# A change to a kernel

A Trainium2 kernel in raw Bass. Each change is traced through the code before it is run; then its result is given, and at the end why.

## The inputs

From the reference program:

~~~python
kernel_name = 'mk_adj_resnorm_d1_adj_r2_4f5836'
_drawn_inputs = setup_inputs
def setup_inputs(seed: int=0):
    np.random.seed(seed)
    _w = jnp.asarray
    def _rec_inputs():
        import jax
        import jax.numpy as jnp
        _gk = jax.random.key(seed)
        x = -0.0005207 + 1.001 * jax.random.normal(jax.random.fold_in(_gk, 1), (4096, 128), jnp.float32)
        _a = jax.random.bernoulli(jax.random.fold_in(_gk, 2), 0.000976562, (4096, 4096))
        _a = jnp.logical_or(_a, jnp.swapaxes(_a, -1, -2))
        _a = jnp.logical_or(_a, jnp.eye(4096, dtype=bool))
        adj = _a.astype(jnp.int32)
        return (x, adj)
    x, adj = _rec_inputs()
    def _L0_gnn_setup():
        import math
        import jax, jax.numpy as jnp
        import numpy as np
        N = 4096
        F_IN = 128
        F_OUT = 128
        key = jax.random.key(seed)
        ks = jax.random.split(key, 9)
        s = 1.0 / math.sqrt(F_IN)
        return {'x': jax.random.normal(ks[0], (N, F_IN), dtype=jnp.float32), 'adj': jax.random.randint(ks[1], (N, N), 0, 2, dtype=jnp.int32), 'Wq': jax.random.uniform(ks[2], (F_OUT, F_IN), jnp.float32, -s, s), 'bq': jax.random.uniform(ks[3], (F_OUT,), jnp.float32, -s, s), 'Wk': jax.random.uniform(ks[4], (F_OUT, F_IN), jnp.float32, -s, s), 'bk': jax.random.uniform(ks[5], (F_OUT,), jnp.float32, -s, s), 'Wv': jax.random.uniform(ks[6], (F_OUT, F_IN), jnp.float32, -s, s), 'bv': jax.random.uniform(ks[7], (F_OUT,), jnp.float32, -s, s)}
    _L0_gnn_all = _L0_gnn_setup()
    _L0_gnn_in = {k: v for k, v in _L0_gnn_all.items() if k in ('Wq', 'bq', 'Wk', 'bk', 'Wv', 'bv')}
    del _L0_gnn_all
    return {'x': x, 'adj': adj, 'L0_gnn_Wq': _L0_gnn_in['Wq'], 'L0_gnn_bq': _L0_gnn_in['bq'], 'L0_gnn_Wk': _L0_gnn_in['Wk'], 'L0_gnn_bk': _L0_gnn_in['bk'], 'L0_gnn_Wv': _L0_gnn_in['Wv'], 'L0_gnn_bv': _L0_gnn_in['bv']}
def setup_inputs(seed=0):
    import zlib
    import numpy as np
    out = dict(_drawn_inputs(seed))
    spreads = {}
    factors = {'L0_gnn_bq': 8.0, 'L0_gnn_bk': 8.0}
    for name, (base, spread) in spreads.items():
        noise = np.random.default_rng([zlib.crc32(name.encode()), seed]).standard_normal(out[name].shape)
        drawn = base * np.exp(spread * noise) if base else spread * noise
        out[name] = jnp.asarray(drawn.astype(out[name].dtype))
    for name, factor in factors.items():
        out[name] = (out[name] * factor).astype(out[name].dtype)
    return out
~~~

## The kernel

This version passes the check below. Lines that stand in the diff are not repeated here, as marked.

~~~python
import math
from contextlib import ExitStack
import concourse.bass as bass
from concourse import mybir
ALU = mybir.AluOpType
ACT = mybir.ActivationFunctionType
AX_X = mybir.AxisListType.X
F32 = mybir.dt.float32
F16 = mybir.dt.float16
I32 = mybir.dt.int32
P = 128
STEPS = 8
BANK = 512
PIECE = 2 * BANK
MASKED = -9000000000000000.0
EPS = 1e-5
LOG_P_SCALE = 15.0 * math.log(2.0)
BY_DMA = 2
# ... lines 19 to 26 stand in the diff
    PIECES = N // PIECE
    BLOCKS = BANK // P
    SCALE = float(D) ** -0.5
    VW = 2 * D + 2
    assert D == P and N == STEPS * BANK and TILES % 2 == 0
    with ExitStack() as ctx:
        def sb(name, shape, dt):
            return ctx.enter_context(nc.sbuf_tensor(name, shape, dt))
        def psum(name, shape):
            return ctx.enter_context(nc.psum_tensor(name, shape, F32))
        def sem(name):
            return ctx.enter_context(nc.semaphore(name))
        ps_scores = [psum(f"ps_scores{n}", [P, PIECE]) for n in range(2)]
        ps_t = [psum(f"ps_t{n}", [P, BANK]) for n in range(2)]
        ps_out = [psum(f"ps_out{n}", [P, BANK]) for n in range(2)]
        x_rows = sb("x_rows", [P, TILES, D], F32)
        x_t = sb("x_t", [P, N], F32)
        w_rows = sb("w_rows", [P, 3, D], F32)
        w_t = sb("w_t", [P, 3, D], F32)
        b_cols = sb("b_cols", [P, 2], F32)
        bv_rows = sb("bv_rows", [P, D], F32)
        ident = sb("ident", [P, P], F32)
        q_hi = sb("q_hi", [P, N], F16)
        q_lo = sb("q_lo", [P, N], F16)
        k_hi = sb("k_hi", [P, N], F16)
        k_lo = sb("k_lo", [P, N], F16)
        v_parts = sb("v_parts", [P, TILES, VW], F16)
        v_sb = sb("v_sb", [P, 2, BLOCKS, D], F32)
        adj_sb = [sb(f"adj{n}", [P, N], I32) for n in range(2)]
        mask_sb = [a[:, :].bitcast(F32) for a in adj_sb]
        s_sb = [sb(f"scores{n}", [P, N], F32) for n in range(2)]
        max_parts = sb("max_parts", [P, 2, PIECES], F32)
        neg_max = sb("neg_max", [P, 2], F32)
        p_hi = sb("p_hi", [P, PE_GROUPS, BANK], F16)
        p_lo = sb("p_lo", [P, PE_GROUPS, BANK], F16)
        p_rows = [sb(f"p_rows{c}", [P, 2 * PIECE], F16) for c in range(BY_DMA)]
# ... lines 63 to 86 stand in the diff
        bv_in = sem("bv_in")
        x_in = [sem(f"x_in{n}") for n in range(4)]
        consts_set = sem("consts_set")
        ident_set = sem("ident_set")
        wt_ready = sem("wt_ready")
        wt_copied = sem("wt_copied")
        xt_ready = sem("xt_ready")
        xt_copied = sem("xt_copied")
        proj_ready = sem("proj_ready")
        proj_hi = sem("proj_hi")
        proj_lo = sem("proj_lo")
        v_ready = sem("v_ready")
        v_copied = sem("v_copied")
        v_lo = sem("v_lo")
        adj_in = [[sem(f"adj_in{n}_{c}") for c in range(PIECES)] for n in range(2)]
        mask_ready = sem("mask_ready")
        scores_ready = sem("scores_ready")
        masked_ready = sem("masked_ready")
        max_found = sem("max_found")
        max_ready = sem("max_ready")
        exp_done = sem("exp_done")
        pt_ready = sem("pt_ready")
# ... lines 109 to 126 stand in the diff
        out_tiled = out.rearrange("(t p) d -> t p d", p=P)
        XQ = TILES // 4
        def ps_xt(g):
            return ps_scores[g // 2 % 2][:, g % 2 * BANK:(g % 2 + 1) * BANK]
        ps_proj = ps_t + ps_out
        proj = [("q", 0, 3)] + [("k", g, g % 4) for g in range(STEPS)]
        AHEAD = len(proj)
        proj += [("q", g, g % 2) for g in range(1, STEPS)]
        def q_at(t):
            return [AHEAD + t - 4] if 0 <= t - 4 < STEPS - 1 else []
        def v_at(t):
            return [t - 1] if 0 <= t - 1 < STEPS else []
        def user_before(n):
            return max([m + 1 for m in range(n) if proj[m][2] == proj[n][2]], default=0)
        def last_user(bank):
            return 1 + max(n for n, p in enumerate(proj) if p[2] == bank)
        def ps_v(g):
            return ps_out[g % 2]
        def pv_count(i, g):
            return STEPS * i + PV_ORDER.index(g) + 1
        def exp_count(i, c):
            return PIECES * i + EXP_ORDER.index(c) + 1
        block = ctx.enter_context(nc.Block())
        @block.sync
        def _(sp):
            for n in range(4):
                if n == 1:
                    sp.dma_start(w_rows[:, 1, :], wk).then_inc(w_in, 16)
                    sp.dma_start(w_rows[:, 0, :], wq).then_inc(w_in, 16)
                    sp.dma_start(w_rows[:, 2, :], wv).then_inc(w_in, 16)
                sp.dma_start(x_rows[:, n * XQ:(n + 1) * XQ, :], x_tiled[:, n * XQ:(n + 1) * XQ, :]).then_inc(x_in[n], 16)
            def load(i, slot):
                for c in range(PIECES):
# ... lines 160 to 166 stand in the diff
                sp.sem_inc(turn_begun, 1)
                sp.dma_start_transpose(p_turned[c][s][:, :, :], p_rows[c][:, :]).then_inc(turned[c], 16)
            def period(p, n, turns_c1=True, stores=True, turns_c0=True):
                if turns_c1:
                    turn(p - 2, n, 1)
                if stores:
                    store(p - 4, n)
                if turns_c0:
                    turn(p - 1, 1 - n, 0)
            load(0, 0)
            load(1, 1)
            period(1, 1, turns_c1=False, stores=False)
            period(2, 0, stores=False)
            period(3, 1, stores=False)
            with sp.Fori(2, TILES // 2) as pair:
                for n in range(2):
                    period(2 * pair + n, n)
            period(TILES, 0)
            period(TILES + 1, 1, turns_c0=False)
            for i in range(TILES - 2, TILES):
                store(i, i % 2)
            for n in range(2):
                sp.wait_ge(stored[n], 16 * (TILES // 2))
# ... lines 190 to 263 stand in the diff
            act.dma_start(b_cols[:, 1:2], bk.rearrange("(p a) -> p a", a=1)).then_inc(b_in, 16)
            act.dma_start(bv_rows[:, :], bv.rearrange("(a d) -> a d", a=1).to_broadcast([P, D])).then_inc(bv_in, 16)
            def copy_x(g):
                act.wait_ge(xt_ready, g + 1)
                nc.scalar.activation(x_t[:, g * BANK:(g + 1) * BANK], ps_xt(g), ACT.Copy).then_inc(xt_copied, 1)
            def high_of_projection(n):
                which, g, bank = proj[n]
                cols = slice(g * BANK, (g + 1) * BANK)
                act.wait_ge(proj_ready, n + 1)
                if which == "k":
                    ins = nc.scalar.activation(k_hi[:, cols], ps_proj[bank][:, :], ACT.Identity, bias=b_cols[:, 1:2])
                else:
                    ins = nc.scalar.activation(q_hi[:, cols], ps_proj[bank][:, :], ACT.Identity, bias=b_cols[:, 0:1])
                ins.then_inc(proj_hi, 1)
            def copy_v(g):
                act.wait_ge(v_ready, g + 1)
                if g >= 2:
                    act.wait_ge(v_lo, g - 1)
                v = ps_v(g)[:, :].rearrange("p (b d) -> p b d", d=D)
                nc.scalar.activation(v_sb[:, g % 2], v, ACT.Copy).then_inc(v_copied, 1)
                nc.scalar.activation(v_parts[:, g * BLOCKS:(g + 1) * BLOCKS, D:2 * D], v, ACT.Copy).then_inc(v_copied, 1)
            copy_x(0)
            copy_x(1)
            act.wait_ge(wt_ready, 1)
            nc.scalar.activation(w_t[:, :, :], ps_t[0][:, 0:3 * D].rearrange("p (n d) -> p n d", d=D), ACT.Copy).then_inc(wt_copied, 1)
            act.wait_ge(b_in, 16 * 2)
            for g in range(2, STEPS + 2):
                if g < STEPS:
                    copy_x(g)
                if g == 2:
                    high_of_projection(0)
                high_of_projection(g - 1)
            def exp_piece(i, s, c):
                if c == EXP_ORDER[0]:
                    act.wait_ge(max_ready, i + 1)
                cols = slice(c * PIECE, (c + 1) * PIECE)
                nc.scalar.activation(s_sb[s][:, cols], s_sb[s][:, cols], ACT.Exp,
                                     bias=neg_max[:, s:s + 1]).then_inc(exp_done, 1)
            def high_part(i, g, first):
                act.wait_ge(pt_ready, PE_GROUPS * i + g - PE_GROUPS + 1)
                if not first:
                    act.wait_ge(pv_done, pv_count(i - 1, g))
                nc.scalar.activation(p_hi[:, g - PE_GROUPS, :], ps_t[g % 2][:, :], ACT.Copy).then_inc(phi_ready, 1)
            def high_rows(i, s, c, first):
                act.wait_ge(exp_done, exp_count(i, c))
                if not first:
                    act.wait_ge(turned[c], 16 * i)
                nc.scalar.activation(p_rows[c][:, 0:PIECE], s_sb[s][:, c * PIECE:(c + 1) * PIECE], ACT.Copy).then_inc(rows_hi, 1)
            def load_piece(i, slot, c):
# ... lines 313 to 334 stand in the diff
                        for g in v_at(STEPS * p + j):
                            copy_v(g)
                        for m in q_at(STEPS * p + j):
                            high_of_projection(m)
                    if j == 0 and loads_end:
                        load_piece(p + 1, 1 - n, 2)
                    if j == 2 and loads_end:
                        load_piece(p + 1, 1 - n, 3)
                    if j == 4 and loads_begin:
# ... lines 344 to 372 stand in the diff
            period(0, 0, has_1=False, has_2=False, has_3=False, warm=False, loads_end=False)
            period(1, 1, has_2=False, has_3=False, warm=False)
            period(2, 0, has_3=False, warm=False)
            period(3, 1)
            with act.Fori(2, TILES // 2 - 1) as pair:
                for n in range(2):
                    period(2 * pair + n, n)
            period(TILES - 2, 0, loads_begin=False)
            period(TILES - 1, 1, loads_end=False, loads_begin=False)
            period(TILES, 0, loads_end=False, loads_begin=False)
            period(TILES + 1, 1, has_1=False, loads_end=False, loads_begin=False)
            period(TILES + 2, 0, has_1=False, has_2=False, loads_end=False, loads_begin=False)
        @block.vector
        def _(dve):
            def low_of_projection(n):
                which, g, bank = proj[n]
                cols = slice(g * BANK, (g + 1) * BANK)
                dve.wait_ge(proj_hi, n + 1)
                if which == "k":
                    ins = nc.vector.scalar_tensor_tensor(out=k_lo[:, cols], in0=ps_proj[bank][:, :], scalar=b_cols[:, 1:2],
                                                         in1=k_hi[:, cols], op0=ALU.add, op1=ALU.subtract)
                else:
# ... lines 395 to 405 stand in the diff
                    if c < BY_DMA:
                        dve.wait_ge(rows_lo, BY_DMA * (i - 2) + c + 1)
                    else:
                        dve.wait_ge(pt_ready, PE_GROUPS * (i - 2) + 2 * (c - BY_DMA) + 2)
                dve.wait_ge(mask_ready, PIECES * i + c + 1)
                dve.wait_ge(scores_ready, PIECES * i + c + 1)
                dve.sem_inc(masking_begun, 1)
                nc.vector.tensor_tensor_reduce(out=s_sb[s][:, cols], in0=ps_scores[c % 2][:, :], in1=mask_sb[s][:, cols],
                                               scale=SCALE, scalar=-3.0e38, op0=ALU.add, op1=ALU.max,
                                               accum_out=max_parts[:, s, c:c + 1]).then_inc(masked_ready, 1)
            def row_max(i, s):
                dve.wait_ge(masked_ready, PIECES * (i + 1))
                nc.vector.tensor_reduce(max_raw[:, s:s + 1], max_parts[:, s, :], AX_X, ALU.max,
                                        negate=True).then_inc(max_found, 1)
                dve.wait_ge(max_found, i + 1)
                nc.vector.tensor_scalar(neg_max[:, s:s + 1], max_raw[:, s:s + 1], LOG_P_SCALE, None,
                                        ALU.add).then_inc(max_ready, 1)
            def low_part(i, g):
# ... lines 424 to 433 stand in the diff
                            low_of_projection(m)
                    if j == 1 and has_2:
                        low_part(p - 2, 6)
                    if j == 3 and has_2:
                        low_part(p - 2, 7)
                    if j == 5 and has_1:
# ... lines 440 to 466 stand in the diff
                which, g, bank = proj[n]
                if user_before(n):
                    pe.wait_ge(proj_lo, user_before(n))
                nc.tensor.matmul(ps_proj[bank][:, :], w_t[:, "qk".index(which), :], x_t[:, g * BANK:(g + 1) * BANK],
                                 start=True, stop=True).then_inc(proj_ready, 1)
            def project_v(g):
                if g < 2:
                    pe.wait_ge(proj_lo, last_user(2 + g))
                else:
                    pe.wait_ge(v_copied, 2 * g - 2)
                for b in range(BLOCKS):
                    t = g * BLOCKS + b
                    last = nc.tensor.matmul(ps_v(g)[:, b * D:(b + 1) * D], x_t[:, t * P:(t + 1) * P], w_t[:, 2, :],
                                            start=True, stop=True)
                last.then_inc(v_ready, 1)
            def transpose_x(g):
                if g % 2 == 0:
                    pe.wait_ge(x_in[g // 2], 16)
                if g >= 4:
                    pe.wait_ge(xt_copied, g - 3)
                for b in range(BLOCKS):
                    last = nc.tensor.transpose(ps_xt(g)[:, b * P:(b + 1) * P], x_rows[:, g * BLOCKS + b, :], ident[:, :])
                last.then_inc(xt_ready, 1)
            pe.wait_ge(ident_set, 1)
            transpose_x(0)
            transpose_x(1)
            pe.wait_ge(w_in, 16 * 3)
            for n in range(3):
                last = nc.tensor.transpose(ps_t[0][:, n * D:(n + 1) * D], w_rows[:, n, :], ident[:, :])
            last.then_inc(wt_ready, 1)
            for g in range(2, STEPS + 2):
                if g < STEPS:
                    transpose_x(g)
                if g == 2:
                    pe.wait_ge(wt_copied, 1)
                    pe.wait_ge(xt_copied, 1)
                    project(0)
                pe.wait_ge(xt_copied, g - 1)
                project(g - 1)
            def scores(i, j, first):
                c = j // 2
                place = ps_scores[c % 2][:, j % 2 * BANK:(j % 2 + 1) * BANK]
                cols = slice(j * BANK, (j + 1) * BANK)
                rows = bass.ds(i * P, P)
                if j % 2 == 0 and not (first and c < 2):
                    pe.wait_ge(masked_ready, PIECES * i + c - 1)
                if first:
                    pe.wait_ge(proj_lo, j + 2)
                nc.tensor.matmul(place, q_hi[:, rows], k_hi[:, cols], start=True, stop=False)
                nc.tensor.matmul(place, q_hi[:, rows], k_lo[:, cols], start=False, stop=False)
                last = nc.tensor.matmul(place, q_lo[:, rows], k_hi[:, cols], start=False, stop=True)
                if j % 2 == 1:
                    last.then_inc(scores_ready, 1)
            def transposes(i, s, g, first):
                pe.wait_ge(exp_done, exp_count(i, g // 2))
                if first and g < PE_GROUPS + 2:
                    pe.wait_ge(proj_lo, last_user(g % 2))
                else:
                    pe.wait_ge(plo_ready, PE_GROUPS * i + g - PE_GROUPS - 1)
                for b in range(BLOCKS):
                    k = g * BLOCKS + b
                    last = nc.tensor.transpose(ps_t[g % 2][:, b * P:(b + 1) * P], s_sb[s][:, k * P:(k + 1) * P], ident[:, :])
                last.then_inc(pt_ready, 1)
            def values(i, s, g, first):
                if g >= PE_GROUPS:
                    pe.wait_ge(plo_ready, PE_GROUPS * i + g - PE_GROUPS + 1)
# ... lines 533 to 539 stand in the diff
                for b in range(BLOCKS):
                    k = g * BLOCKS + b
                    if g >= PE_GROUPS:
                        high = p_hi[:, g - PE_GROUPS, b * P:(b + 1) * P]
                        low = p_lo[:, g - PE_GROUPS, b * P:(b + 1) * P]
                    else:
                        high = p_turned[g // 2][s][:, g % 2 * BLOCKS + b, :]
                        low = p_turned[g // 2][s][:, PIECE // P + g % 2 * BLOCKS + b, :]
                    nc.tensor.matmul(ps_out[s][:, 0:2 * D + 1], high, v_parts[:, k, 0:2 * D + 1],
                                     start=(g == PV_ORDER[0] and b == 0), stop=False)
                    last = nc.tensor.matmul(ps_out[s][:, D:2 * D + 1], low, v_parts[:, k, D:2 * D + 1],
                                            start=False, stop=(g == PV_ORDER[-1] and b == BLOCKS - 1))
                last.then_inc(pv_done, 1)
            def period(p, n, has_scores=True, has_1=True, has_2=True, warm=True):
                for j in range(STEPS):
                    if has_scores:
                        scores(p, j, not warm and p == 0)
                    if not warm:
                        for g in v_at(STEPS * p + j):
                            project_v(g)
                        for m in q_at(STEPS * p + j):
                            project(m)
                    if j == 0 and has_2:
                        transposes(p - 2, n, 6, False)
                    if j == 2 and has_2:
                        transposes(p - 2, n, 7, False)
                    if j == 4 and has_1:
                        transposes(p - 1, 1 - n, 4, not warm)
                    if j == 6 and has_1:
                        transposes(p - 1, 1 - n, 5, not warm)
                    if j < 7 and has_2:
                        values(p - 2, n, PV_ORDER[j + 1], False)
                    if j == 7 and has_1:
                        values(p - 1, 1 - n, PV_ORDER[0], not warm)
            period(0, 0, has_1=False, has_2=False, warm=False)
            period(1, 1, has_2=False, warm=False)
            pe.wait_ge(proj_lo, len(proj))
            pe.wait_ge(v_lo, STEPS)
            period(2, 0)
            period(3, 1)
            with pe.Fori(2, TILES // 2) as pair:
                for n in range(2):
                    period(2 * pair + n, n)
            period(TILES, 0, has_scores=False)
            period(TILES + 1, 1, has_scores=False, has_1=False)
_INS = ["x", "adj", "L0_gnn_Wq", "L0_gnn_bq", "L0_gnn_Wk", "L0_gnn_bk", "L0_gnn_Wv", "L0_gnn_bv"]
def kernel(**inputs):
    import numpy as _np
    import concourse.bacc as _bacc
    from concourse.bass_utils import run_bass_kernel_spmd as _run
    nc = _bacc.Bacc("TRN2", target_bir_lowering=False, num_devices=1)
    arrays, args = {}, []
    for name in _INS:
        a = _np.ascontiguousarray(inputs[name])
        arrays[f"in_{name}_dram"] = a
        args.append(nc.dram_tensor(f"in_{name}_dram", a.shape, mybir.dt.from_np(a.dtype), kind="ExternalInput").ap())
    out = nc.dram_tensor("out_0_dram", inputs["x"].shape, F32, kind="ExternalOutput").ap()
    attention_kernel(nc, *args, out)
    r = _run(nc, [arrays], core_ids=[0])
    return r.results[0]["out_0_dram"]
~~~

## The check

Each version is built for the chip and then run in the instruction-level simulator with its race detector on. The run must end, and the outputs must be finite and agree with the reference within bounds. A version can fail by a data race, a semaphore race, a deadlock, NaN or inf, wrong values, a read of memory that it has not written, or a refusal by the build. The simulator fills memory that was never written with NaN and refuses most reads of bytes that still belong to an earlier tile.

## Change 1, to the kernel above

~~~diff
--- before.py
+++ after.py
@@ -19,8 +19,9 @@
 PE_GROUPS = 4
 PV_ORDER = (4, 5, 0, 1, 6, 7, 2, 3)
 EXP_ORDER = (0, 2, 1, 3)
-POOL_OPS = 11
-HAS_ATT, HAS_Y, HAS_MEAN = 2, 5, 6
+ATT_OPS = 3
+FIN_OPS = 7
+HAS_NEG, HAS_RES, HAS_Y, HAS_STATS, HAS_VAR, HAS_VAR_EPS = 1, 2, 3, 4, 5, 6
 def attention_kernel(nc, x, adj, wq, bq, wk, bk, wv, bv, out):
     N, D = x.shape
     TILES = N // P
@@ -63,24 +64,17 @@
         p_turned = [[sb(f"p_turned{c}_{n}", [P, 2 * PIECE // P, P], F16) for n in range(2)] for c in range(BY_DMA)]
         max_raw = sb("max_raw", [P, 2], F32)
         recip = sb("recip", [P, 2], F32)
-        att2 = sb("att2", [P, 2, 2 * D], F32)
-        att_sum = sb("att_sum", [P, 2, D], F32)
+        att_part = sb("att_part", [P, 2, D], F32)
         att = sb("att", [P, 2, D], F32)
         neg = sb("neg", [P, 2, D], F32)
-        pos = sb("pos", [P, 2, D], F32)
         exp_neg = sb("exp_neg", [P, 2, D], F32)
         res = sb("res", [P, 2, D], F32)
         y = sb("y", [P, 2, D], F32)
-        act_junk = sb("act_junk", [P, D], F32)
-        y_sum = sb("y_sum", [P, 2], F32)
-        neg_mean = sb("neg_mean", [P, 2], F32)
-        sq_sum = sb("sq_sum", [P, 2], F32)
-        var = sb("var", [P, 2], F32)
+        halves = sb("halves", [P, 2, 6], F32)
+        moments = sb("moments", [P, 2, 2], F32)
         rstd = sb("rstd", [P, 2], F32)
-        stat_consts = sb("stat_consts", [P, 5], F32)
-        expm1 = sb("expm1", [P, 2, D], F32)
         var_eps = sb("var_eps", [P, 2], F32)
-        centred = sb("centred", [P, 2, D], F32)
+        half_power = sb("half_power", [P, 1], F32)
         y_out = sb("y_out", [P, 2, D], F32)
         w_in = sem("w_in")
         b_in = sem("b_in")
@@ -109,18 +103,17 @@
         phi_ready = sem("phi_ready")
         plo_ready = sem("plo_ready")
         masking_begun = sem("masking_begun")
+        mask_begun = sem("mask_begun")
+        stats_begun = sem("stats_begun")
         turn_begun = sem("turn_begun")
         rows_hi = sem("rows_hi")
         rows_lo = sem("rows_lo")
         turned = [sem(f"turned{c}") for c in range(BY_DMA)]
         pv_done = sem("pv_done")
-        recip_ready = sem("recip_ready")
-        att_ready = sem("att_ready")
-        relu_ready = sem("relu_ready")
+        att_done = sem("att_done")
+        rstd_ready = sem("rstd_ready")
+        fin_done = sem("fin_done")
         expneg_ready = sem("expneg_ready")
-        ysum_ready = sem("ysum_ready")
-        sqsum_ready = sem("sqsum_ready")
-        pool_done = sem("pool_done")
         stored = [sem(f"stored{n}") for n in range(2)]
         x_tiled = x.rearrange("(t p) d -> p t d", p=P)
         adj_tiled = adj.rearrange("(t p) m -> t p m", p=P)
@@ -160,7 +153,7 @@
                     cols = slice(c * PIECE, (c + 1) * PIECE)
                     sp.dma_start(adj_sb[slot][:, cols], adj_tiled[i, :, cols]).then_inc(adj_in[slot][c], 16)
             def store(i, slot):
-                sp.wait_ge(pool_done, POOL_OPS * (i + 1))
+                sp.wait_ge(fin_done, FIN_OPS * (i + 1))
                 sp.dma_start(out_tiled[i], y_out[:, slot, :]).then_inc(stored[slot], 16)
             def turn(i, s, c):
                 sp.wait_ge(rows_lo, BY_DMA * i + c + 1)
@@ -190,74 +183,56 @@
         @block.gpsimd
         def _(pool):
             nc.gpsimd.memset(ident[:, :], 0.0).then_inc(consts_set, 1)
-            for n, value in enumerate((-1.0 / D, 1.0 / D, EPS, -0.5, -1.0)):
-                nc.gpsimd.memset(stat_consts[:, n:n + 1], value).then_inc(consts_set, 1)
+            nc.gpsimd.memset(half_power[:, :], -0.5).then_inc(consts_set, 1)
             nc.gpsimd.memset(v_parts[:, :, 2 * D:VW], 1.0).then_inc(consts_set, 1)
-            pool.wait_ge(consts_set, 7)
+            pool.wait_ge(consts_set, 3)
             nc.gpsimd.affine_select(out=ident[:, :], in_=ident[:, :], compare_op=ALU.not_equal, fill=1.0,
                                     base=0, pattern=[[-1, P]], channel_multiplier=1).then_inc(ident_set, 1)
-            for g in range(STEPS):
+            def low_of_v(g):
                 rows = slice(g * BLOCKS, (g + 1) * BLOCKS)
                 pool.wait_ge(v_copied, 2 * g + 2)
                 nc.gpsimd.tensor_tensor(v_parts[:, rows, 0:D], v_sb[:, g % 2], v_parts[:, rows, D:2 * D],
                                         ALU.subtract).then_inc(v_lo, 1)
+            def mask_piece(i, s, c):
+                cols = slice(c * PIECE, (c + 1) * PIECE)
+                pool.wait_ge(adj_in[s][c], 8 * (i - s) + 16)
+                pool.sem_inc(mask_begun, 1)
+                nc.gpsimd.tensor_scalar(mask_sb[s][:, cols], adj_sb[s][:, cols], 0.0, MASKED / SCALE,
+                                        ALU.is_le, ALU.mult).then_inc(mask_ready, 1)
             def low_rows(i, s, c):
                 pool.wait_ge(rows_hi, BY_DMA * i + c + 1)
                 nc.gpsimd.tensor_tensor(p_rows[c][:, PIECE:], s_sb[s][:, c * PIECE:(c + 1) * PIECE], p_rows[c][:, 0:PIECE],
                                         ALU.subtract).then_inc(rows_lo, 1)
-            def finish_y(i, s, first):
-                base = POOL_OPS * i
-                if not first:
-                    pool.wait_ge(stored[s], 8 * (i - s))
-                pool.wait_ge(att_ready, i + 1)
-                nc.gpsimd.tensor_tensor(att_sum[:, s, :], att2[:, s, 0:D], att2[:, s, D:2 * D], ALU.add).then_inc(pool_done, 1)
-                pool.wait_ge(pool_done, base + 1)
-                nc.gpsimd.tensor_tensor(att[:, s, :], att_sum[:, s, :], bv_rows[:, :], ALU.add).then_inc(pool_done, 1)
-                pool.wait_ge(relu_ready, 2 * i + 1)
-                nc.gpsimd.tensor_tensor(res[:, s, :], pos[:, s, :], x_rows[:, bass.ds(i, 1), :], ALU.add).then_inc(pool_done, 1)
-                pool.wait_ge(expneg_ready, i + 1)
-                nc.gpsimd.tensor_tensor(expm1[:, s, :], exp_neg[:, s, :], stat_consts[:, 4:5].to_broadcast([P, D]),
-                                        ALU.add).then_inc(pool_done, 1)
-                pool.wait_ge(pool_done, base + 4)
-                nc.gpsimd.tensor_tensor(y[:, s, :], res[:, s, :], expm1[:, s, :], ALU.add).then_inc(pool_done, 1)
-            def finish_norm(i, s):
+            def inverse_std(i, s):
                 one = slice(s, s + 1)
-                base = POOL_OPS * i
-                pool.wait_ge(ysum_ready, i + 1)
-                nc.gpsimd.tensor_tensor(neg_mean[:, one], y_sum[:, one], stat_consts[:, 0:1], ALU.mult).then_inc(pool_done, 1)
-                pool.wait_ge(pool_done, base + 6)
-                nc.gpsimd.tensor_tensor(centred[:, s, :], y[:, s, :], neg_mean[:, one].to_broadcast([P, D]),
-                                        ALU.add).then_inc(pool_done, 1)
-                pool.wait_ge(sqsum_ready, i + 1)
-                nc.gpsimd.tensor_tensor(var[:, one], sq_sum[:, one], stat_consts[:, 1:2], ALU.mult).then_inc(pool_done, 1)
-                pool.wait_ge(pool_done, base + 8)
-                nc.gpsimd.tensor_tensor(var_eps[:, one], var[:, one], stat_consts[:, 2:3], ALU.add).then_inc(pool_done, 1)
-                pool.wait_ge(pool_done, base + 9)
-                nc.gpsimd.tensor_tensor(rstd[:, one], var_eps[:, one], stat_consts[:, 3:4], ALU.pow).then_inc(pool_done, 1)
-                pool.wait_ge(pool_done, base + 10)
-                nc.gpsimd.tensor_tensor(y_out[:, s, :], centred[:, s, :], rstd[:, one].to_broadcast([P, D]),
-                                        ALU.mult).then_inc(pool_done, 1)
-            def period(p, n, has_rows=True, has_end=True, first=False):
-                if has_end:
-                    finish_y(p - 3, 1 - n, first)
-                if has_rows:
-                    low_rows(p - 1, 1 - n, 0)
-                if has_end:
-                    finish_norm(p - 3, 1 - n)
-                if has_rows:
-                    low_rows(p - 1, 1 - n, 1)
-            period(1, 1, has_end=False)
+                pool.wait_ge(fin_done, FIN_OPS * i + HAS_VAR_EPS)
+                nc.gpsimd.tensor_tensor(rstd[:, one], var_eps[:, one], half_power[:, :], ALU.pow).then_inc(rstd_ready, 1)
+            def period(p, n, has_rows=True, makes_mask=True, has_end=True, warm=True):
+                for j in range(STEPS):
+                    if j == 1 and has_end:
+                        inverse_std(p - 4, n)
+                    if not warm and 0 < STEPS * p + j <= STEPS:
+                        low_of_v(STEPS * p + j - 1)
+                    if j == 3 and has_rows:
+                        low_rows(p - 1, 1 - n, 0)
+                    if j == 7 and has_rows:
+                        low_rows(p - 1, 1 - n, 1)
+                    if j % 2 == 1 and makes_mask:
+                        mask_piece(p + 1, 1 - n, j // 2)
+            for c in range(PIECES):
+                mask_piece(0, 0, c)
+            period(0, 0, has_rows=False, has_end=False, warm=False)
+            period(1, 1, has_end=False, warm=False)
             period(2, 0, has_end=False)
-            pool.wait_ge(bv_in, 16)
-            period(3, 1, first=True)
-            period(4, 0, first=True)
-            period(5, 1)
-            with pool.Fori(3, TILES // 2) as pair:
+            period(3, 1, has_end=False)
+            with pool.Fori(2, TILES // 2 - 1) as pair:
                 for n in range(2):
                     period(2 * pair + n, n)
-            period(TILES, 0)
-            period(TILES + 1, 1, has_rows=False)
-            period(TILES + 2, 0, has_rows=False)
+            period(TILES - 2, 0)
+            period(TILES - 1, 1, makes_mask=False)
+            period(TILES, 0, makes_mask=False)
+            for i in range(TILES - 3, TILES):
+                inverse_std(i, i % 2)
         @block.scalar
         def _(act):
             act.dma_start(b_cols[:, 0:1], bq.rearrange("(p a) -> p a", a=1)).then_inc(b_in, 16)
@@ -313,22 +288,9 @@
                 act.wait_ge(masked_ready, PIECES * (i - 2) + c + 1)
                 cols = slice(c * PIECE, (c + 1) * PIECE)
                 act.dma_start(adj_sb[slot][:, cols], adj_tiled[i, :, cols]).then_inc(adj_in[slot][c], 16)
-            def attention(i, s):
-                act.wait_ge(recip_ready, i + 1)
-                nc.scalar.activation(att2[:, s, :], ps_out[s][:, 0:2 * D], ACT.Copy, scale=recip[:, s:s + 1]).then_inc(att_ready, 1)
             def elu_exp(i, s):
-                act.wait_ge(pool_done, POOL_OPS * i + HAS_ATT)
-                nc.scalar.activation(pos[:, s, :], att[:, s, :], ACT.Relu).then_inc(relu_ready, 1)
-                nc.scalar.activation(neg[:, s, :], att[:, s, :], ACT.Relu, scale=-1.0).then_inc(relu_ready, 1)
-                act.wait_ge(relu_ready, 2 * i + 2)
-                nc.scalar.activation(exp_neg[:, s, :], neg[:, s, :], ACT.Exp, scale=-1.0).then_inc(expneg_ready, 1)
-            def row_sum(i, s):
-                act.wait_ge(pool_done, POOL_OPS * i + HAS_Y)
-                nc.scalar.activation(act_junk[:, :], y[:, s, :], ACT.Copy, accum_out=y_sum[:, s:s + 1]).then_inc(ysum_ready, 1)
-            def square_sum(i, s):
-                act.wait_ge(pool_done, POOL_OPS * i + HAS_MEAN)
-                nc.scalar.activation(act_junk[:, :], y[:, s, :], ACT.Square, bias=neg_mean[:, s:s + 1],
-                                     accum_out=sq_sum[:, s:s + 1]).then_inc(sqsum_ready, 1)
+                act.wait_ge(fin_done, FIN_OPS * i + HAS_NEG)
+                nc.scalar.activation(exp_neg[:, s, :], neg[:, s, :], ACT.Exp).then_inc(expneg_ready, 1)
             def period(p, n, has_1=True, has_2=True, has_3=True, warm=True, loads_end=True, loads_begin=True):
                 for j in range(STEPS):
                     if not warm:
@@ -344,29 +306,23 @@
                         load_piece(p + 2, n, 0)
                     if j == 6 and loads_begin:
                         load_piece(p + 2, n, 1)
-                    if j == 0 and has_3:
-                        attention(p - 3, 1 - n)
                     if j == 1 and has_2:
                         high_part(p - 2, 6, not warm and p == 2)
                     if j == 1 and has_1:
                         exp_piece(p - 1, 1 - n, 0)
                     if j == 2 and has_1:
                         high_rows(p - 1, 1 - n, 0, not warm and p == 1)
-                    if j == 2 and has_3:
-                        elu_exp(p - 3, 1 - n)
                     if j == 3 and has_2:
                         high_part(p - 2, 7, not warm and p == 2)
                     if j == 3 and has_1:
                         exp_piece(p - 1, 1 - n, 2)
                     if j == 4 and has_3:
-                        row_sum(p - 3, 1 - n)
+                        elu_exp(p - 3, 1 - n)
                     if j == 5 and has_1:
                         high_part(p - 1, 4, not warm and p == 1)
                         exp_piece(p - 1, 1 - n, 1)
                     if j == 6 and has_1:
                         high_rows(p - 1, 1 - n, 1, not warm and p == 1)
-                    if j == 6 and has_3:
-                        square_sum(p - 3, 1 - n)
                     if j == 7 and has_1:
                         high_part(p - 1, 5, not warm and p == 1)
                         exp_piece(p - 1, 1 - n, 3)
@@ -395,11 +351,6 @@
                     ins = nc.vector.scalar_tensor_tensor(out=q_lo[:, cols], in0=ps_proj[bank][:, :], scalar=b_cols[:, 0:1],
                                                          in1=q_hi[:, cols], op0=ALU.add, op1=ALU.subtract)
                 ins.then_inc(proj_lo, 1)
-            def mask_piece(i, s, c):
-                cols = slice(c * PIECE, (c + 1) * PIECE)
-                dve.wait_ge(adj_in[s][c], 8 * (i - s) + 16)
-                nc.vector.tensor_scalar(mask_sb[s][:, cols], adj_sb[s][:, cols], 0.0, MASKED / SCALE,
-                                        ALU.is_le, ALU.mult).then_inc(mask_ready, 1)
             def masked_piece(i, s, c, first):
                 cols = slice(c * PIECE, (c + 1) * PIECE)
                 if not first:
@@ -424,10 +375,44 @@
                 dve.wait_ge(phi_ready, PE_GROUPS * i + g - PE_GROUPS + 1)
                 nc.vector.tensor_tensor(p_lo[:, g - PE_GROUPS, :], ps_t[g % 2][:, :], p_hi[:, g - PE_GROUPS, :],
                                         ALU.subtract).then_inc(plo_ready, 1)
-            def reciprocal(i, s):
+            def recip_of(i, s):
                 dve.wait_ge(pv_done, STEPS * (i + 1))
-                nc.vector.reciprocal(recip[:, s:s + 1], ps_out[s][:, 2 * D:2 * D + 1]).then_inc(recip_ready, 1)
-            def period(p, n, has_scores=True, has_1=True, has_2=True, warm=True, makes_mask=True):
+                nc.vector.reciprocal(recip[:, s:s + 1], ps_out[s][:, 2 * D:2 * D + 1]).then_inc(att_done, 1)
+            def att_of_low(i, s):
+                dve.wait_ge(att_done, ATT_OPS * i + 1)
+                nc.vector.scalar_tensor_tensor(out=att_part[:, s, :], in0=ps_out[s][:, 0:D], scalar=recip[:, s:s + 1],
+                                               in1=bv_rows[:, :], op0=ALU.mult, op1=ALU.add).then_inc(att_done, 1)
+            def att_of_high(i, s):
+                dve.wait_ge(att_done, ATT_OPS * i + 2)
+                nc.vector.scalar_tensor_tensor(out=att[:, s, :], in0=ps_out[s][:, D:2 * D], scalar=recip[:, s:s + 1],
+                                               in1=att_part[:, s, :], op0=ALU.mult, op1=ALU.add).then_inc(att_done, 1)
+            def elu_parts(i, s):
+                dve.wait_ge(att_done, ATT_OPS * (i + 1))
+                nc.vector.tensor_scalar(neg[:, s, :], att[:, s, :], 0.0, None, ALU.min).then_inc(fin_done, 1)
+                nc.vector.scalar_tensor_tensor(out=res[:, s, :], in0=att[:, s, :], scalar=0.0, in1=x_rows[:, bass.ds(i, 1), :],
+                                               op0=ALU.max, op1=ALU.add).then_inc(fin_done, 1)
+            def residual(i, s):
+                dve.wait_ge(expneg_ready, i + 1)
+                dve.wait_ge(fin_done, FIN_OPS * i + HAS_RES)
+                nc.vector.scalar_tensor_tensor(out=y[:, s, :], in0=exp_neg[:, s, :], scalar=-1.0, in1=res[:, s, :],
+                                               op0=ALU.add, op1=ALU.add).then_inc(fin_done, 1)
+            def stats(i, s):
+                dve.wait_ge(fin_done, FIN_OPS * i + HAS_Y)
+                nc.vector.bn_stats(halves[:, s, :], y[:, s, :]).then_inc(fin_done, 1)
+            def variance(i, s):
+                dve.wait_ge(fin_done, FIN_OPS * i + HAS_STATS)
+                dve.sem_inc(stats_begun, 1)
+                nc.vector.bn_aggr(moments[:, s, :], halves[:, s, :]).then_inc(fin_done, 1)
+            def guarded_variance(i, s):
+                dve.wait_ge(fin_done, FIN_OPS * i + HAS_VAR)
+                nc.vector.tensor_scalar(var_eps[:, s:s + 1], moments[:, s, 1:2], EPS, None, ALU.add).then_inc(fin_done, 1)
+            def normed(i, s, first):
+                if not first:
+                    dve.wait_ge(stored[s], 8 * (i - s))
+                dve.wait_ge(rstd_ready, i + 1)
+                nc.vector.tensor_scalar(y_out[:, s, :], y[:, s, :], moments[:, s, 0:1], rstd[:, s:s + 1],
+                                        ALU.subtract, ALU.mult).then_inc(fin_done, 1)
+            def period(p, n, has_scores=True, has_1=True, has_2=True, has_3=True, has_4=True, warm=True):
                 for j in range(STEPS):
                     if not warm:
                         for m in q_at(STEPS * p + j):
@@ -440,27 +425,44 @@
                         low_part(p - 1, 4)
                     if j == 7 and has_1:
                         low_part(p - 1, 5)
-                    if j == 7 and has_2:
-                        reciprocal(p - 2, n)
                     if j % 2 == 1 and has_scores:
                         masked_piece(p, n, j // 2, not warm and p < 2)
-                        if makes_mask:
-                            mask_piece(p + 1, 1 - n, j // 2)
                     if j == 7 and has_scores:
                         row_max(p, n)
+                    if j == 1 and has_3:
+                        elu_parts(p - 3, 1 - n)
+                    if j == 5 and has_3:
+                        residual(p - 3, 1 - n)
+                    if j == 7 and has_3:
+                        stats(p - 3, 1 - n)
+                    if j == 7 and has_2:
+                        recip_of(p - 2, n)
+                    if j == 7 and has_3:
+                        variance(p - 3, 1 - n)
+                    if j == 7 and has_2:
+                        att_of_low(p - 2, n)
+                    if j == 7 and has_3:
+                        guarded_variance(p - 3, 1 - n)
+                    if j == 7 and has_2:
+                        att_of_high(p - 2, n)
+                    if j == 3 and has_4:
+                        normed(p - 4, n, not warm)
             for n in range(AHEAD):
                 low_of_projection(n)
-                if n >= AHEAD - PIECES:
-                    mask_piece(0, 0, n - AHEAD + PIECES)
-            period(0, 0, has_1=False, has_2=False, warm=False)
-            period(1, 1, has_2=False, warm=False)
-            with dve.Fori(1, TILES // 2 - 1) as pair:
+            period(0, 0, has_1=False, has_2=False, has_3=False, has_4=False, warm=False)
+            period(1, 1, has_2=False, has_3=False, has_4=False, warm=False)
+            dve.wait_ge(bv_in, 16)
+            period(2, 0, has_3=False, has_4=False)
+            period(3, 1, has_4=False)
+            period(4, 0, warm=False)
+            period(5, 1)
+            with dve.Fori(3, TILES // 2) as pair:
                 for n in range(2):
                     period(2 * pair + n, n)
-            period(TILES - 2, 0)
-            period(TILES - 1, 1, makes_mask=False)
             period(TILES, 0, has_scores=False)
             period(TILES + 1, 1, has_scores=False, has_1=False)
+            period(TILES + 2, 0, has_scores=False, has_1=False, has_2=False)
+            period(TILES + 3, 1, has_scores=False, has_1=False, has_2=False, has_3=False)
         @block.tensor
         def _(pe):
             def project(n):
@@ -533,7 +535,7 @@
                 else:
                     pe.wait_ge(turned[g // 2], 16 * i + 16)
                 if g == PV_ORDER[0] and not first:
-                    pe.wait_ge(att_ready, i - 1)
+                    pe.wait_ge(att_done, ATT_OPS * (i - 1))
                 if first:
                     pe.wait_ge(v_copied, 2 * STEPS)
                     pe.wait_ge(v_lo, STEPS)
~~~

### Trace

1. The diff, hunk by hunk.
 - Constants: `POOL_OPS` and the `HAS_*` names give way to `ATT_OPS = 3`, `FIN_OPS = 7` and new `HAS_*`.
 - Buffers: `att_part`, `halves`, `moments`, `half_power` are new; `att2`, `pos`, `centred` and others go.
 - Semaphores: `att_done`, `fin_done`, `rstd_ready`, `mask_begun`, `stats_begun`.
 - SP: `store` now waits on `fin_done`.
 - Pool: it takes over the masks, the V low part inside periods, and the power; the sums and normalization leave it.
 - ACT: only `elu_exp` remains of the ending, at j == 4.
 - DVE: masks leave; reciprocal, attention, ELU parts, residual, statistics and `normed` enter, with extra periods up to `TILES + 3`.
 - PE: `values` waits on `att_done`.

2. Arithmetic. `neg` = min(att, 0), `exp_neg` = exp(neg), `res` = max(att, 0) + x, y = exp_neg - 1 + res. This equals ELU plus residual. The attention value is (low columns × recip + bias) + high columns × recip, the same sum as the two halves added before. `bn_stats` writes six values and `bn_aggr` two; `normed` subtracts column 0 and multiplies by (column 1 + EPS)^-0.5. No algebraic change is found.

3. Engine and memory legality. DVE takes one PSUM tensor input in `att_of_low` (`ps_out[s][:, 0:D]`) with SBUF `bv_rows`, which respects the one-PSUM-input rule of the Trainium skill's PSUM page. The Pool's `tensor_scalar` and `tensor_tensor` touch SBUF only. `half_power` is set by the second memset, and `pool.wait_ge(consts_set, 3)` counts exactly three increments. `bv_rows` is covered by `dve.wait_ge(bv_in, 16)` before period 2, the first period with `recip_of`.

4. Does PE reuse an output bank too early? Tile i uses `ps_out[i % 2]`, previously held by tile i-2. `pe.wait_ge(att_done, ATT_OPS * (i - 1))` at i = 2 is 3, all of tile 0. At i = 31 it is 90, all of tiles 0 to 29. At i = 1 it is 0, and PE has waited for all `proj_lo` and `v_lo` before period 2. The bank order holds.

5. Masks on Pool. `mask_piece(p + 1, 1 - n, c)` waits `adj_in[s][c]` for 8(i-s)+16: tile 0 needs 16, tile 1 needs 16, tile 2 needs 32. `mask_ready` rises four per tile in order, matching `PIECES * i + c + 1`. The last mask is made in period 30 for tile 31, and period 31 has `makes_mask=False`. In the prologue `low_of_v(0..7)` runs at steps 1 to 8, eight in all, before period 1 continues. ACT's `copy_v(g)` for g ≥ 2 waits `v_lo` g-1, already issued by Pool one step earlier. Each mask piece's own wait is only for its load, and no cycle is seen.

6. Now the shared counter `fin_done`. Per tile, seven increments are intended: neg 1, res 2, y 3, stats 4, variance 5, guarded variance 6, `normed` 7. The DVE period issues `elu_parts(p - 3)` at j == 1, `normed(p - 4)` at j == 3, `residual(p - 3)` at j == 5, and the statistics at j == 7. Is the seventh of tile i really before the first of tile i+1?

7. By hand. Period 3 (`has_4=False`): `elu_parts(0)` gives 1, 2; `residual(0)` 3; `stats(0)` 4; `variance(0)` 5; `guarded_variance(0)` 6. Period 4: j == 1, `elu_parts(1)` gives 7, 8. Only then j == 3, `normed(0)` gives 9. `residual(1)` makes 10, then 11, 12, 13. Period 5: `elu_parts(2)` gives 14, 15; `normed(1)` gives 16. So `normed(i)` is number 7(i+1)+2, not 7(i+1).

8. Which waits does that disturb?
 - `elu_exp(1)` waits 8: neg is increment 7 and res is 8, so the wait covers neg.
 - `residual(1)` waits 9, reached by `normed(0)`, which is after res at 8.
 - `stats(1)` waits 10, which is y of tile 1.
 - `variance(1)` waits 11 and `guarded_variance(1)` 12, both exact.
 - `inverse_std(1)` waits 13, exact.
 - `store(0)` waits `FIN_OPS * 1` = 7, which is neg of tile 1. The write of `y_out[:, 0, :]` is increment 9.

9. Does something else order `store(0)` behind `normed(0)`? SP issues it in period 4, the first pass of `sp.Fori(2, ...)`, after `turn(2, 0, 1)`. That turn waits `rows_lo` ≥ 6, made by Pool at period 3, j == 7, from ACT's rows of tile 2; nothing there depends on DVE's period 4, j == 3. `turn`'s work concerns `p_rows` and `p_turned` of earlier tiles. Between increments 7 and 9 DVE still has the res instruction, a 1024-column `masked_piece(4, 0, 0)` ahead in j == 1 (issued before `elu_parts`), another at j == 3 that needs new scores, and the wait for `rstd_ready`. Within j == 3 `masked_piece` comes before `normed`. The DMA can therefore read slot 0 while nothing has written it.

10. Middle trip: `store(10)` waits 77, which is neg of tile 11 in period 14, j == 1; `normed(10)` writes at 79, j == 3. The store reads slot 0 with tile 8's rows and overlaps the write. Conversely `normed(10)` waits `stored[0]` ≥ 80, the five stores of tiles 0 to 8, and so does not wait for store 10. The last: `store(31)` waits 224. No later tile adds to the count, and the total is 32 × 7 = 224, so only the last store is properly covered.

11. Remaining checks. `normed` in period 4 has `first=True`; in period 5 it waits `stored[1]` ≥ 0. The `fin_done` increments all come from DVE, a strict FIFO engine by the Trainium skill, so the counter has one source and the flaw is the threshold, not mixed sources. All waits stay reachable, so a deadlock is not seen. `rstd[s]` for tile i+2 is written after count 7(i+2)+6, which follows `normed(i)`.

12. Weighing. The store of tiles 0 to 30 is unordered against the DVE write to the same `y_out` slot on every schedule, since its threshold is two increments short. A run without a detector would store never-written bytes for tile 0, and stale rows later. With the detector on, the unordered DMA read and DVE write of `y_out` is the expected first report; an unwritten-read report is the close second. Forecast: failure by a data race.

Verdict before the run: it fails with a data race (chance of passing: 3 in 100).

### Result

The version failed with a data race.

~~~text
RaceCondition: Single-core race (core 0)
WRITE(y_out) without proper synchronization with prior op READ(y_out) that updates stored0 to 16, but this WRITE only waited on stored0 >= 0. The prior op is SDMA packets on HWDGE queue of SP (qSPDynamicHW) engines 0,1,2,3,4,5,6,7,8,9,10,11,12,13,14,15 (#21 on engine 0).
Prior Instruction I-109 :  SP DMACopy out=[dt.float32@out_0_dram_set:R[SP_tmp_107][[128, 128], [1, 128]], R64[SP_bcreg1_lo:SP_bcreg1_hi]] in=[dt.float32@y_out_set:[[256, 128], [1, 128]], R64[SP_bcreg1_lo:SP_bcreg1_hi]] queue=qSPDynamicHW mode=Copy oob_is_err=True cce_op=AluOpType.bypass single_packet=False ant_dge_precooked=True  update:S[stored0]+=16
Current Instruction I-1009 : DVE TensorScalarPtr wait:S[rstd_ready]>=1 out=[dt.float32@y_out_set:[[256, 128], [1, 128]]] in=[dt.float32@y_set:[[256, 128], [1, 128]], dt.float32@moments_set:[[4, 128], [1, 1]], dt.float32@rstd_set:[[2, 128], [1, 1]]] op0=AluOpType.subtract reverse0=False op1=AluOpType.mult reverse1=False apply_transpose=False is_tensor_scalar_addr=False is_scalar_tensor_tensor=False is_tensor_tensor_scan=False negate_second_output=False  update:S[fin_done]++1
~~~

## Trying a fix

Steps 7 to 9 found it: I-109 is `store(0)`, bringing `stored0` to 16, and I-1009, with `rstd_ready` >= 1, is `normed(0)`. Its zero wait on `stored0` is right. `normed(p - 4)` must precede `elu_parts(p - 3, 1 - n)`, making every `FIN_OPS` threshold exact, including the last.

~~~diff
--- before.py
+++ after.py
@@ -430,4 +430,6 @@
                     if j == 7 and has_scores:
                         row_max(p, n)
+                    if j == 1 and has_4:
+                        normed(p - 4, n, not warm)
                     if j == 1 and has_3:
                         elu_parts(p - 3, 1 - n)
@@ -446,6 +448,4 @@
                     if j == 7 and has_2:
                         att_of_high(p - 2, n)
-                    if j == 3 and has_4:
-                        normed(p - 4, n, not warm)
             for n in range(AHEAD):
                 low_of_projection(n)
~~~

`normed(0)` becomes increment 7 and `elu_parts(1)` gives 8 and 9, so each `store(i)` waits for its own write, the last at 224. The earlier `normed` waits sooner for `rstd_ready`, but Pool's `inverse_std` needs only increment 7i + 6 from the previous DVE period, and the awaited store is two periods old. No cycle appears. A fault hidden behind the first report remains the main risk. Chance of passing: 82 in 100.

The patched version passed the check.

The pass bears out that giving `normed(p - 4)` its turn ahead of `elu_parts(p - 3, 1 - n)` orders every store behind its own write; the patched version was not run on a chip. It cures the fault. DVE now waits for Pool's power and the earlier store at j == 1, without `masked_piece` at j == 3 in between. No other printed place needs mending.

## Why change 1 failed

A cumulative wait covers an operation counted on its semaphore only if its increment stands at or below the threshold in issue order. Before the change, Pool issued all eleven operations of a tile within one period, so thresholds were exact. On a chip (not run) the early DMA can read unwritten or older rows: the Trainium skill's DMA page says that semaphore waits happen on the issuing sequencer, before dispatch. Harm there is real.

The trace in hindsight. Step 7 decided it, by counting DVE's issue order; step 9 found no other order.

Step 1: "it takes over the masks, the V low part inside periods, and the power" is true of the masks alone, since Pool already computed the V low part and the power; the reciprocal likewise was already on DVE and does not "enter" it.

Step 5: "already issued by Pool one step earlier" is false. `copy_v(g)` stands at step g+1 and needs `low_of_v(g-2)`, at step g-1, two earlier.

Step 7: "`normed(i)` is number 7(i+1)+2" fails for tile 31, which is 224; step 10 corrects it.

Step 9: "Between increments 7 and 9 DVE still has" `masked_piece(4, 0, 0)` is false. That piece precedes increment 7; `masked_piece(4, 0, 1)` lies between.

Step 12: "never-written bytes for tile 0, and stale rows later" misses tile 1: `store(1)` waits 14, the first slot 1 write is 16.

The result settles that the race is reported before any unwritten read. The patched version's pass shows that the check finds no second fault behind it.

To carry over. When several operations of overlapping tiles share one cumulative semaphore on an engine, number its increments in real issue order across periods, and check each threshold against the operation it is meant to cover, the last one of a tile above all.
